# A change to a kernel

A Trainium2 kernel in raw Bass. Each change is traced through the code before it is run; then its result is given, and at the end why.

## The inputs

From the reference program:

~~~python
kernel_name = 'mk_seq_postln_d4_jaxref_r8_2ce64b'
~~~

The reference program's inputs, by name, type and shape:

~~~text
L0_attn_query: float32 [1, 2048, 128]
L0_attn_Wq: float32 [128, 128]
L0_attn_bq: float32 [128]
L0_attn_Wk: float32 [128, 128]
L0_attn_bk: float32 [128]
L0_attn_Wv: float32 [128, 128]
L0_attn_bv: float32 [128]
L0_attn_Wo: float32 [128, 128]
L0_attn_bo: float32 [128]
L0_ffn_router_w: float32 [8, 128]
L0_ffn_router_b: float32 [8]
L0_ffn_w1: float32 [8, 1024, 128]
L0_ffn_b1: float32 [8, 1024]
L0_ffn_w2: float32 [8, 128, 512]
L0_ffn_b2: float32 [8, 128]
L1_attn_Wq: float32 [128, 128]
L1_attn_bq: float32 [128]
L1_attn_Wk: float32 [128, 128]
L1_attn_bk: float32 [128]
L1_attn_Wv: float32 [128, 128]
L1_attn_bv: float32 [128]
L1_attn_Wo: float32 [128, 128]
L1_attn_bo: float32 [128]
L1_attn_decay_param: float32 []
L1_ffn_w1_w: float32 [512, 128]
L1_ffn_w1_s: float32 [512]
L1_ffn_w2_w: float32 [512, 128]
L1_ffn_w2_s: float32 [512]
L1_ffn_h1_w: float32 [512, 512]
L1_ffn_h1_s: float32 [512]
L1_ffn_h2_w: float32 [512, 512]
L1_ffn_h2_s: float32 [512]
L1_ffn_w3_w: float32 [128, 512]
L1_ffn_w3_s: float32 [128]
L2_attn_W_in: float32 [128, 256]
L2_attn_conv_x_w: float32 [4, 1, 128]
L2_attn_conv_x_b: float32 [128]
L2_attn_conv_z_w: float32 [4, 1, 128]
L2_attn_conv_z_b: float32 [128]
L2_attn_W_xdbl: float32 [128, 96]
L2_attn_W_dt: float32 [64, 128]
L2_attn_inv_dt: float32 [128]
L2_attn_D: float32 [128]
L2_attn_W_out: float32 [256, 128]
L2_attn_b_out: float32 [128]
L2_ffn_wqkv: float32 [2, 128, 1536]
L2_ffn_q_scale: float32 [2, 64]
L2_ffn_k_scale: float32 [2, 64]
L2_ffn_wo: float32 [2, 512, 128]
L2_ffn_ln_g: float32 [2, 128]
L2_ffn_ln_b: float32 [2, 128]
L2_ffn_w1: float32 [2, 128, 682]
L2_ffn_b1: float32 [2, 682]
L2_ffn_w2: float32 [2, 341, 128]
L2_ffn_b2: float32 [2, 128]
L3_attn_scaling: float32 [64]
L3_attn_qkv_w: float32 [1536, 128]
L3_attn_qkv_b: float32 [1536]
L3_attn_o_w: float32 [128, 1024]
L3_attn_o_b: float32 [128]
L3_ffn_w1_w: float32 [512, 128]
L3_ffn_w1_s: float32 [512]
L3_ffn_w2_w: float32 [512, 128]
L3_ffn_w2_s: float32 [512]
L3_ffn_h1_w: float32 [512, 512]
L3_ffn_h1_s: float32 [512]
L3_ffn_h2_w: float32 [512, 512]
L3_ffn_h2_s: float32 [512]
L3_ffn_w3_w: float32 [128, 512]
L3_ffn_w3_s: float32 [128]
~~~

## The kernel

This version passes the check below. Parts that the changes do not touch are left out, as marked.

~~~python
from contextlib import ExitStack
import numpy as np
import concourse.bass as bass
from concourse import mybir
F32 = mybir.dt.float32
BF16 = mybir.dt.bfloat16
F16 = mybir.dt.float16
I32 = mybir.dt.int32
U32 = mybir.dt.uint32
ALU = mybir.AluOpType
ACT = mybir.ActivationFunctionType
AX = mybir.AxisListType
T, P, NT, NB = 2048, 128, 16, 4
# ... lines 14 to 38 left out
        self.sem, self.base = sem, base
    def __call__(self, n):
        return self.sem, self.base + n
class Core:
# ... lines 43 to 47 left out
        self.X = sb("X", [P, NT, P])
# ... lines 49 to 61 left out
        self.PS = ctx.enter_context(nc.psum_tensor("PS", [P, 8, 512], F32))
# ... lines 63 to 65 left out
    def counter(self, name, n):
        if name not in self.sems:
            if self.retired:
                self.sems[name], self.raised[name] = self.retired.pop()
            else:
                self.sems[name], self.raised[name] = self.ctx.enter_context(self.nc.semaphore("s_" + name)), 0
        base = self.raised[name]
        self.raised[name] = base + n
        return Signal(self.sems[name], base)
# ... lines 75 to 80 left out
    def cb(self, name, a=0, b=None, p0=0, p1=P):
        o, w = BOFF[name]
        return self.CBB[p0:p1, o + a:o + (w if b is None else b)]
# ... lines 84 to 86 left out
    def bank(self, b, n=512, p0=0, p1=P):
# ... lines 88 to 100 left out
        self.cb, self.x, self.w2, self.cb2, self.cbb, self.wout, self.f1w, self.l2w, self.l3w, self.f3w = (
            k.counter("ld_" + n, 16) for n in names)
# ... lines 103 to 106 left out
        e.dma_start(k.CB[:, 0:c1], A["cb"][:, 0:c1]).then_inc(self.cb.sem, 16)
# ... lines 108 to 112 left out
        e.dma_start(k.CB[:, c1:], A["cb"][:, c1:]).then_inc(self.cb2.sem, 16)
# ... lines 114 to 203 left out
class LayerNorm:
    STEPS = 13
# ... lines 206 to 232 left out
    def dve_scale(self, e, b):
        k, n = self.k, self.group
        b0 = b + 1 - n
        at = self.STEPS * (b0 // n)
# ... lines 237 to 239 left out
        at = rsqrt(k, e, rs, var, 4 * n, b0 * 4, self.step, at + 1)
# ... lines 241 to 260 left out
class L0Attention:
# ... lines 262 to 267 left out
        tiles = lambda ap: ap.rearrange("p (t f) -> p t f", t=NT)
# ... lines 269 to 276 left out
        self.QT, self.CQT = wk(o, 2048), wk(o + 2048, 2048)
# ... lines 278 to 304 left out
        self.at = k.counter("l0_at", 4)
# ... lines 306 to 312 left out
        k, PS = self.k, self.k.PS
# ... lines 314 to 370 left out
        k, PS, c = self.k, self.k.PS, self.k.c
# ... lines 372 to 404 left out
    def dve(self, e):
        k, PS, c = self.k, self.k.PS, self.k.c
        self.xt.dve(e)
        for t in range(NT + 1):
            u = t - 1
            if t < NT:
                bk, sm = (2, 3, 0, 1)[t % 4], self.SM[t % 2]
# ... lines 412 to 445 left out
        for t in range(NT + 1):
            if t < NT:
                nb = self.NUM[t % 3]
                for i in range(2):
                    n, half = 2 * t + i, nb[:, 144 * i:144 * i + 144]
                    e.wait_ge(*self.sine(n + 1))
                    e.scalar_tensor_tensor(out=half, in0=PS[:, 2 + n % 4, 144:288], scalar=c("cos", t, t + 1), in1=half, op0=ALU.mult, op1=ALU.add).then_inc(self.cosine.sem)
            if t:
                u = t - 1
                n2 = self.NUM[u % 3].rearrange("p (b f) -> p b f", b=2)
                den, nv = n2[:, :, 128:144], n2[:, :, 0:128].rearrange("p b (h d) -> p b h d", d=8)
# ... lines 457 to 481 left out
class Experts:
# ... lines 483 to 510 left out
        self.bias = k.counter("moe_biases", 2)
        self.zero = k.counter("moe_gates_zero", 1)
        self.logit = k.counter("moe_logits", 1)
        self.top = k.counter("moe_top", 46)
# ... lines 515 to 534 left out
        for src, o, n in ((W0[:, x * 1024:(x + 1) * 1024], 0, 256), (W0[:, 8192 + x * 512:8192 + (x + 1) * 512], 1024, 128)):
            yield src[:, part * n:(part + 1) * n], slice(o + part * n, o + (part + 1) * n)
    def pe(self, e):
        k, PS = self.k, self.k.PS
# ... lines 539 to 552 left out
        def first(i):
# ... lines 554 to 559 left out
            for half in range(2):
                bk, o = (i % 2, kb * 128) if not half else (2 + i % 3, 512 + kb * 128)
# ... lines 562 to 671 left out
        k, PS, c = self.k, self.k.PS, self.k.c
# ... lines 673 to 706 left out
    def gates(self, e):
        k, PS, c, top = self.k, self.k.PS, self.k.c, self.top
# ... lines 709 to 734 left out
        e.tensor_tensor(G, G, O1, ALU.add).then_inc(top.sem)
        e.wait_ge(*self.zero(1))
        e.wait_ge(*top(41))
        e.tensor_copy(GP[:, :, 0:8], G).then_inc(top.sem)
        e.wait_ge(*top(42))
        e.tensor_tensor(RG, G, GP[:, :, 0:8], ALU.subtract).then_inc(top.sem)
        e.wait_ge(*top(43))
        e.tensor_copy(GP[:, :, 32:40], RG).then_inc(top.sem)
        e.wait_ge(*top(44))
        e.tensor_tensor(RG, RG, GP[:, :, 32:40], ALU.subtract).then_inc(top.sem)
        e.wait_ge(*top(45))
        e.tensor_copy(GP[:, :, 64:72], RG).then_inc(top.sem)
    def pool(self, e):
        self.begin.meet(e)
        e.memset(self.GP, 0.0).then_inc(self.zero.sem)
# ... lines 750 to 755 left out
class DecayAttention:
# ... lines 757 to 762 left out
        tiles = lambda ap: ap.rearrange("p (t f) -> p t f", t=NT)
        self.w = k.W2[:, 520:1032]
        self.QT, self.KT = wk(0, 2048), wk(2048, 2048)
# ... lines 766 to 792 left out
    def pe(self, e):
        k, PS, w = self.k, self.k.PS, self.w
# ... lines 795 to 824 left out
        for b in range(NB + 1):
            if b < NB:
# ... lines 827 to 830 left out
                for j in range(4):
                    s_ = slice((4 * b + j) * 128, (4 * b + j + 1) * 128)
                    i = e.matmul(PS[:, 6 + b % 2, j * 128:(j + 1) * 128], self.KT[:, s_], self.QT[:, s_], start=True, stop=True)
# ... lines 834 to 855 left out
    def act(self, e):
# ... lines 857 to 861 left out
        e.activation(SC[:, 2:3], SC[:, 1:2], ACT.Exp).then_inc(self.dexp.sem)
# ... lines 863 to 865 left out
        e.activation(self.DT, c("expn"), ACT.Exp, scale=la).then_inc(self.dexp.sem)
        e.activation(self.DROW, c("trow"), ACT.Exp, scale=la).then_inc(self.dexp.sem)
        e.activation(SC[:, 6:7], c("scol"), ACT.Exp, scale=la).then_inc(self.dexp.sem)
        e.wait_ge(*self.dec(6))
        e.activation(SC[:, 7:8], SC[:, 9:10], ACT.Exp).then_inc(self.dexp.sem)
        for b in range(NB):
            tb = self.TM[b]
            e.wait_ge(*self.qk(5 * b + self.KNEG))
            e.activation(tb, tb, ACT.Exp).then_inc(self.kexp.sem)
        for p in range(8):
            tb = self.TM[p % 4]
            e.wait_ge(*self.kvs(3 * p + self.KN))
            e.activation(tb[:, 256:512], tb[:, 256:512], ACT.Exp).then_inc(self.kvexp.sem)
        for b in range(NB):
            e.wait_ge(*self.outs(b + 1))
            e.activation(self.OT[:, b * 512:(b + 1) * 512], k.bank(2 + b), ACT.Copy).then_inc(self.ot.sem)
        for b in range(NB):
            self.ln.act(e, b)
    def dve(self, e):
        k, PS, c, SC = self.k, self.k.PS, self.k.c, self.SC
# ... lines 886 to 901 left out
        for b in range(NB):
            s_, tb, at = slice(b * 512, (b + 1) * 512), self.TM[b], 5 * b
            e.wait_ge(*self.proj(2 * b + 1))
            e.tensor_scalar(self.QT[:, s_], k.bank(2 + 2 * b % 4), c("l1bq"), None, ALU.add).then_inc(self.qk.sem)
            if not b:
                e.wait_ge(*self.dexp(4))
            e.wait_ge(*self.qk(at + self.Q))
            e.tensor_tensor(self.QDT[:, s_].rearrange("p (c n) -> p c n", n=128), self.QT[:, s_].rearrange("p (c n) -> p c n", n=128),
                            self.DROW.unsqueeze(1).broadcast_to([P, 4, 128]), ALU.mult).then_inc(self.qk.sem)
            e.wait_ge(*self.proj(2 * b + 2))
            e.tensor_scalar(tb, k.bank(3 + 2 * b % 4), c("l1bk"), 0.0, ALU.add, ALU.min).then_inc(self.qk.sem)
            e.tensor_scalar(self.KT[:, s_], k.bank(3 + 2 * b % 4), c("l1bk"), 0.0, ALU.add, ALU.max).then_inc(self.qk.sem)
            e.wait_ge(*self.kexp(b + 1))
            e.wait_ge(*self.qk(at + self.KPOS))
            e.tensor_tensor(self.KT[:, s_], self.KT[:, s_], tb, ALU.add).then_inc(self.qk.sem)
        two = lambda ap: ap.rearrange("p (t f) -> p t f", t=2)
        bias = c("l1bkv").rearrange("p (s f) -> p s f", s=2)
        for p in range(10):
            if p < 8:
# ... lines 921 to 927 left out
                e.tensor_tensor(two(tb[:, 0:256]), p4[:, :, 0, :], bias[:, 0:1, :].broadcast_to([P, 2, 128]), ALU.add).then_inc(self.kvs.sem)
                e.tensor_tensor(self.V[:, 2 * p:2 * p + 2, :], p4[:, :, 1, :], bias[:, 1:2, :].broadcast_to([P, 2, 128]), ALU.add).then_inc(self.kvs.sem)
# ... lines 930 to 940 left out
            if p >= 2:
# ... lines 942 to 945 left out
                for j in range(2):
                    t = 2 * u + j
                    src = PS[:, u % 2, j * 128:(j + 1) * 128]
                    if t == 0:
                        e.tensor_copy(self.MS[:, 1, :], src).then_inc(self.state.sem)
                    elif t < NT - 1:
                        e.wait_ge(*self.state(t))
                        e.scalar_tensor_tensor(out=self.MS[:, t + 1, :], in0=self.MS[:, t, :], scalar=SC[:, 7:8], in1=src, op0=ALU.mult, op1=ALU.add).then_inc(self.state.sem)
        for b in range(NB):
# ... lines 955 to 957 left out
            e.tensor_tensor(four(self.PT[b % 2]), four(k.bank(6 + b % 2)), self.DT.unsqueeze(1).broadcast_to([P, 4, 128]), ALU.mult).then_inc(self.prob.sem)
# ... lines 959 to 962 left out
    def pool(self, e):
        k = self.k
        self.begin.meet(e)
        e.tensor_tensor(k.X[:, :, :], k.X[:, :, :], k.c("l1bo").unsqueeze(1).broadcast_to([P, NT, P]), ALU.add).then_inc(self.biased.sem)
class Ternary:
# ... lines 968 to 990 left out
    def pe(self, e):
        k, PS = self.k, self.k.PS
# ... lines 993 to 995 left out
        for n in range(32):
            b, ob, half = n // 8, n // 2 % 4, n % 2
            s_, o = slice(b * 512, (b + 1) * 512), half * 512 + ob * 128
# ... lines 999 to 1006 left out
        for n in range(32):
            layer, b, ob = n // 16, n // 4 % 4, n % 4
            s_ = slice(b * 512, (b + 1) * 512)
            wl, src = (self.h1, self.H1) if not layer else (self.h2, self.H2)
# ... lines 1011 to 1017 left out
            for kb in range(4):
                i = e.matmul(k.bank(2 + (n + 2) % 6), wl[:, kb, ob * 128:(ob + 1) * 128], src[:, kb, s_], start=kb == 0, stop=kb == 3)
# ... lines 1020 to 1029 left out
    def act(self, e):
# ... lines 1031 to 1034 left out
        for i in range(4):
            q = slice(i * 256, (i + 1) * 256)
            e.activation(self.WP[0][:, q], self.W[:, q], ACT.Copy).then_inc(self.wh.sem)
        for b in range(NB):
            s_ = slice(b * 512, (b + 1) * 512)
            self.xt.ready(e, b)
            e.activation(self.XP[0][:, s_], k.XT[:, s_], ACT.Copy).then_inc(self.xh.sem)
        for n in range(16):
# ... lines 1043 to 1046 left out
            e.activation(self.S1[n % 3], k.bank(2 + 2 * n % 6), ACT.Silu, scale=c(f + "s1", ob, ob + 1)).then_inc(self.silu.sem)
        for n in range(32):
            layer, b, ob = n // 16, n // 4 % 4, n % 4
            s_ = slice(b * 512, (b + 1) * 512)
            dst, sc = (self.H2, "h1") if not layer else (self.H1, "h2")
            e.wait_ge(*self.mid(n + 1))
            e.activation(dst[:, ob, s_], k.bank(2 + (n + 2) % 6), ACT.Gelu, scale=c(f + sc, ob, ob + 1)).then_inc(self.gelu.sem)
        for b in range(NB):
            self.ln.act(e, b)
    def dve(self, e):
        k, PS, c, f = self.k, self.k.PS, self.k.c, self.f
        self.xt.dve(e)
        self.begin.meet(e)
        for i in range(4):
            q = slice(i * 256, (i + 1) * 256)
            e.wait_ge(*self.wh(i + 1))
            e.tensor_tensor(self.WP[1][:, q], self.W[:, q], self.WP[0][:, q], ALU.subtract).then_inc(self.wl.sem)
        for b in range(NB):
            s_ = slice(b * 512, (b + 1) * 512)
# ... lines 1066 to 1072 left out
        for b in range(NB):
# ... lines 1074 to 1076 left out
            e.tensor_tensor(k.XB[:, :, :], four(PS[:, 2 + (b + 4) % 6, :]), c(f + "s3").unsqueeze(1).broadcast_to([P, 4, P]), ALU.mult).then_inc(self.scaled.sem)
# ... lines 1078 to 1081 left out
class Mamba:
    def __init__(self, k, ld, rows):
# ... lines 1084 to 1103 left out
        self.zero = k.counter("mb_zero", 5)
# ... lines 1105 to 1134 left out
    def pe(self, e):
        k, PS = self.k, self.k.PS
# ... lines 1137 to 1142 left out
        for b in range(NB + 1):
# ... lines 1144 to 1152 left out
            if b:
                u = b - 1
                s_ = slice(u * 512, (u + 1) * 512)
# ... lines 1156 to 1197 left out
        for b in range(NB):
# ... lines 1199 to 1205 left out
            for j in range(4):
                s_ = slice((4 * b + j) * 128, (4 * b + j + 1) * 128)
# ... lines 1208 to 1226 left out
    def rows_b(self, e, n, b):
# ... lines 1228 to 1230 left out
        e.matmul(self.k.bank(i % 2), self.k.cb("selB", n * 128, (n + 1) * 128), self.SPL[:, b * 512:(b + 1) * 512], start=True, stop=True).then_inc(self.selB.sem)
    def rows_c(self, e, n, b):
# ... lines 1233 to 1238 left out
        e.matmul(self.k.bank(2 + i % 2), self.k.cb("selC", n * 128, (n + 1) * 128), self.SPL[:, b * 512:(b + 1) * 512], start=True, stop=True).then_inc(self.selC.sem)
# ... lines 1240 to 1242 left out
    def act(self, e):
        k, c, PS = self.k, self.k.c, self.k.PS
        self.xt.act(e)
        self.begin.meet(e)
        for b in range(NB):
            e.wait_ge(*self.proj(b + 1))
            e.activation(self.PX[:, 1 + b * 512:1 + (b + 1) * 512], k.bank(2 + b), ACT.Copy).then_inc(self.xz.sem)
        n = 4
        for b in range(NB + 2):
            if b < NB:
                s_ = slice(b * 512, (b + 1) * 512)
                e.wait_ge(*self.conv(4 * b + 4))
                e.activation(self.U[:, s_], self.TMP[:, s_], ACT.Silu, bias=c("cxb")).then_inc(self.u.sem)
                e.wait_ge(*self.proj(5 + b))
                e.activation(self.PZ[:, 1 + b * 512:1 + (b + 1) * 512], k.bank(2 + n % 4), ACT.Copy).then_inc(self.xz.sem)
                n += 1
            if 1 <= b < NB + 1:
                u = b - 1
                s_ = slice(u * 512, (u + 1) * 512)
                e.wait_ge(*self.low(2 * u + 1))
                e.activation(self.LOW[0:64, s_], PS[0:64, 2 + n % 4, :], ACT.Copy).then_inc(self.part.sem)
                n += 1
                e.wait_ge(*self.low(2 * u + 2))
                e.activation(self.SPL[0:32, s_], PS[0:32, 2 + n % 4, :], ACT.Copy).then_inc(self.part.sem)
                n += 1
                e.wait_ge(*self.rem(u + 1))
                e.activation(self.SPL[32:64, s_], self.REM[0:32, s_], ACT.Copy).then_inc(self.part.sem)
                e.wait_ge(*self.part(4 * u + self.MD))
                e.activation(self.MID[0:32, s_], self.SPL[32:64, s_], ACT.Copy).then_inc(self.part.sem)
            if b >= 2:
                s_ = slice((b - 2) * 512, (b - 1) * 512)
                e.wait_ge(*self.rem2(b - 1))
                e.activation(self.SPL[64:96, s_], self.REM[0:32, s_], ACT.Copy).then_inc(self.part3.sem)
        e.wait_ge(*self.zero(5))
        for b in range(NB):
            e.wait_ge(*self.dt(b + 1))
            e.activation(self.E1[:, b * 512:(b + 1) * 512], k.bank(2 + b), ACT.Abs, bias=self.inv2).then_inc(self.dabs.sem)
        e.wait_ge(*self.dabs(4))
        e.activation(self.E1, self.E1, ACT.Exp, scale=-1.0).then_inc(self.dexp.sem)
        e.wait_ge(*self.dexp(1))
        for b in range(NB):
            s_ = slice(b * 512, (b + 1) * 512)
            e.activation(self.E2[:, s_], self.E1[:, s_], ACT.Ln, bias=c("ones", 0, 1)).then_inc(self.dln.sem)
# ... lines 1286 to 1294 left out
        e.activation(self.ZS, self.ZS, ACT.Silu, bias=c("czb")).then_inc(self.zs.sem)
        for b in range(NB):
            self.ln.act(e, b)
    def decay_of(self, e, n):
# ... lines 1299 to 1302 left out
        e.activation(self.DA[n % 2], self.DE, ACT.Exp, scale=-float(n + 1)).then_inc(self.decay.sem)
    def copy_c(self, e, n, b):
# ... lines 1305 to 1308 left out
        e.activation(self.CS[i % 4], self.k.bank(2 + i % 2), ACT.Copy).then_inc(self.cs.sem)
    def dve(self, e):
        k, c, PS = self.k, self.k.c, self.k.PS
        self.xt.dve(e)
        self.begin.meet(e)
        for src in (self.PX, self.PZ):
            e.memset(src[:, 0:1], 0.0).then_inc(self.zero.sem)
            e.memset(src[:, 2049:2051], 0.0).then_inc(self.zero.sem)
        e.tensor_scalar(self.inv2, c("invdt"), 2.0, None, ALU.mult).then_inc(self.zero.sem)
        e.wait_ge(*self.zero(4))
        for b in range(NB + 2):
# ... lines 1320 to 1322 left out
            if 1 <= b < NB + 1:
                u = b - 1
                s_ = slice(u * 512, (u + 1) * 512)
# ... lines 1326 to 1328 left out
            if b >= 2:
                u = b - 2
                s_ = slice(u * 512, (u + 1) * 512)
                e.wait_ge(*self.part(4 * u + self.PM))
                e.tensor_tensor(self.REM[0:32, s_], self.REM[0:32, s_], self.MID[0:32, s_], ALU.subtract).then_inc(self.rem2.sem)
        e.wait_ge(*self.zero(5))
# ... lines 1335 to 1339 left out
        for b in range(NB):
            s_ = slice(b * 512, (b + 1) * 512)
# ... lines 1342 to 1364 left out
        for b in range(NB):
            s_ = slice(b * 512, (b + 1) * 512)
# ... lines 1367 to 1371 left out
    def taps(self, e, dst, src, a, n, w, js, done, at):
        c = self.k.c
        for j in js:
            if not j:
                e.tensor_scalar(dst, src[:, a:a + n], c(w, 0, 1), None, ALU.mult).then_inc(done.sem)
            else:
                e.wait_ge(*done(at + j))
                e.scalar_tensor_tensor(out=dst, in0=src[:, a + j:a + j + n], scalar=c(w, j, j + 1), in1=dst, op0=ALU.mult, op1=ALU.add).then_inc(done.sem)
    def scale_in(self, e, n, b):
        i, s_ = 4 * n + b, slice(b * 512, (b + 1) * 512)
# ... lines 1382 to 1385 left out
    def pool(self, e):
# ... lines 1387 to 1390 left out
        e.tensor_tensor(k.X[:, :, :], k.X[:, :, :], k.c("bout").unsqueeze(1).broadcast_to([P, NT, P]), ALU.add).then_inc(self.biased.sem)
        for n in range(16):
            e.wait_ge(*self.scan(n + 1))
            for b in range(NB):
                i, s_ = 4 * n + b, slice(b * 512, (b + 1) * 512)
# ... lines 1396 to 1398 left out
class LocalAttention:
    STEPS = 15
    def __init__(self, k, ld, l):
        self.k, self.ld, self.l, self.begin = k, ld, l, Barrier(k)
        o0 = l * 3114
        self.wqkv = k.W0[:, o0:o0 + 1536]
        self.wo = k.W0[:, o0 + 1536:o0 + 2048].rearrange("p (k f) -> p k f", k=4)
        at = [0]
        def take(n):
            at[0] += n
            return k.wk(at[0] - n, n)
        heads = lambda ap, h: ap.rearrange("p (h n) -> p h n", h=h)
        self.CT = take(2048).rearrange("p (t s d) -> p t s d", t=NT, s=2)
        self.SN = take(2048).rearrange("p (t s d) -> p t s d", t=NT, s=2)
        self.QK = [take(1024) for _ in range(2)]
        self.RO = [take(1024) for _ in range(2)]
# ... lines 1415 to 1421 stand in the diff
        self.SS, self.RS = take(32)[:, 0:16], take(32)[:, 0:16]
# ... lines 1423 to 1429 stand in the diff
        self.vproj = k.counter("la_v_proj", 16)
        self.qk = k.counter("la_qk", 16)
        self.v = k.counter("la_v", 16)
        self.sq = k.counter("la_squares", 16)
        self.step = k.counter("la_norm_steps", 16 * self.STEPS)
# ... lines 1435 to 1441 stand in the diff
        self.rden = k.counter("la_rden", 16)
        self.prob = k.counter("la_probs", 32)
        self.ptr = k.counter("la_probs_turned", 32)
        self.ptr2 = k.counter("la_probs_turned_before", 30)
        self.pt = k.counter("la_probs_copied", 62)
        self.pv = k.counter("la_outputs", 16)
# ... lines 1448 to 1459 stand in the diff
            if i < NT:
                self.pe_project(e, i)
            if 4 <= i < NT + 4:
                self.pe_turn_probs(e, i - 4, 0)
            if i < NT:
                self.pe_values(e, i)
            if 4 <= i < NT + 4:
                self.pe_turn_probs(e, i - 4, 1)
            if 2 <= i < NT + 2:
                self.pe_scores(e, i - 2, 0)
# ... lines 1470 to 1483 left out
    def pe_project(self, e, t):
        k = self.k
        s_ = slice(t * 128, (t + 1) * 128)
# ... lines 1487 to 1494 left out
    def pe_values(self, e, t):
        k = self.k
        if t >= 5:
            e.wait_ge(*self.ott(t - 4))
        elif t >= 2:
            e.wait_ge(*self.v(t - 1))
        e.matmul(k.bank(6 + (t + 1) % 2), k.XT[:, t * 128:(t + 1) * 128], self.wqkv[:, 1024:1536], start=True, stop=True).then_inc(self.vproj.sem)
    def pe_turn_heads(self, e, t):
        k = self.k
        e.wait_ge(*self.rot(t + 1))
# ... lines 1505 to 1511 stand in the diff
    def turned(self, t, hg):
# ... lines 1513 to 1521 stand in the diff
            e.wait_ge(*self.exp(2 * t - 1))
        elif t >= 2:
# ... lines 1524 to 1536 stand in the diff
        px, bk = self.PX[t % 2], 2 + 2 * hg
        e.wait_ge(*self.prob(2 * t + hg + 1))
        if t + 1 + hg >= NT:
            e.wait_ge(*self.pt(self.turned(t - 1, hg)))
# ... lines 1541 to 1547 stand in the diff
        if t:
            for i in range(4):
                m = e.matmul(PS[64:128, bk + 1, i * 64:(i + 1) * 64], px[:, hg * 4 + i, 0:64], k.eye[:, 0:64], start=True, stop=True)
            m.then_inc(self.ptr2.sem)
    def pe_weigh(self, e, i):
        k, PS, t = self.k, self.k.PS, i - 4
        bk, v, before = 6 + i % 2, self.VV[t % 6], self.VV[(t - 1) % 6]
        if i >= 5:
            e.wait_ge(*self.added(i - 4))
        else:
            e.wait_ge(*self.v(4))
        for j in range(4):
            if j % 2 == 0:
                e.wait_ge(*self.pt(self.turned(t, j // 2)))
            for q in range(2):
                h = 2 * j + q
                m = e.matmul(PS[64 * q:64 * q + 64, bk, j * 128:(j + 1) * 128], v[:, h, :], self.PT[:, h, 0:128], start=True, stop=True)
            if t:
                for q in range(2):
                    h = 2 * j + q
                    m = e.matmul(PS[64 * q:64 * q + 64, bk, j * 128:j * 128 + 64], before[:, h, :], self.PT[:, h, 128:192], start=False, stop=True, skip_group_check=True)
        m.then_inc(self.pv.sem)
# ... lines 1570 to 1576 stand in the diff
            if 4 <= i:
                self.act_turn_probs(e, i - 4, 0)
            if i < NT:
                self.act_values(e, i)
            if 4 <= i:
                self.act_turn_probs(e, i - 4, 1)
            if 2 <= i < NT + 2:
                self.act_exp(e, i - 2, 0)
            if 4 <= i:
                self.act_weigh(e, i)
            if i < NT:
# ... lines 1588 to 1592 left out
    def act_project(self, e, t):
# ... lines 1594 to 1597 left out
        e.activation(self.QK[t % 2].rearrange("p (b n) -> p b n", b=2), self.k.PS[:, 0:2, :], ACT.Copy).then_inc(self.qk.sem)
    def act_values(self, e, t):
        if t >= 6:
            e.wait_ge(*self.pv(t - 4))
        e.wait_ge(*self.vproj(t + 1))
        e.activation(self.VV[t % 6], self.k.PS[:, 6 + (t + 1) % 2, :].rearrange("p (h d) -> p h d", h=8), ACT.Copy).then_inc(self.v.sem)
    def act_squares(self, e, t):
        if t >= 2:
            e.wait_ge(*self.turn(t - 1))
        e.wait_ge(*self.qk(t + 1))
        e.activation(self.RO[t % 2], self.QK[t % 2], ACT.Square).then_inc(self.sq.sem)
    def act_turn_heads(self, e, t):
        k = self.k
        if t >= 2:
# ... lines 1612 to 1621 stand in the diff
            e.wait_ge(*self.ptr(2 * (t - 1)))
            if t >= 3:
# ... lines 1624 to 1631 stand in the diff
        if t and not hg:
            e.wait_ge(*self.pv(t))
        e.wait_ge(*self.ptr(2 * t + hg + 1))
        e.activation(self.PT[:, hs, 0:128], k.bank(bk).rearrange("p (h n) -> p h n", h=4), ACT.Copy).then_inc(self.pt.sem)
        if t:
            e.wait_ge(*self.ptr2(2 * (t - 1) + hg + 1))
            e.activation(self.PT[64:128, hs, 128:192], k.PS[64:128, bk + 1, 0:256].rearrange("p (h n) -> p h n", h=4), ACT.Copy).then_inc(self.pt.sem)
    def act_weigh(self, e, i):
        t = i - 4
        if t:
            e.wait_ge(*self.out(t))
        e.wait_ge(*self.pv(t + 1))
        e.activation(self.OTT, self.k.bank(6 + i % 2), ACT.Copy).then_inc(self.ott.sem)
# ... lines 1645 to 1652 stand in the diff
        e.wait_ge(*self.table(8))
        if self.kept:
            e.wait_ge(*self.kept(16))
        for i in range(NT + 5):
            if 5 <= i:
                t = i - 5
                e.wait_ge(*self.out(t + 1))
                e.tensor_tensor(k.X[:, t, :], k.X[:, t, :], k.bank(6 + i % 2, 128), ALU.add).then_inc(self.added.sem)
            if 1 <= i <= NT:
                self.dve_normalise(e, i - 1)
            if 3 <= i < NT + 3:
                den = self.DEN[(i - 3) % 2]
                e.wait_ge(*self.exp(2 * (i - 3) + 2))
                e.reciprocal(den[:, 1, :], den[:, 0, :]).then_inc(self.rden.sem)
# ... lines 1667 to 1675 left out
    def dve_normalise(self, e, t):
        k, qk, ro, step = self.k, self.QK[t % 2], self.RO[t % 2], self.step
        at = self.STEPS * t
        e.wait_ge(*self.sq(t + 1))
        if t:
            e.wait_ge(*step(at))
        e.tensor_reduce(self.SS, ro.rearrange("p (h d) -> p h d", h=16), AX.X, ALU.add).then_inc(step.sem)
        e.wait_ge(*step(at + 1))
        e.tensor_scalar(self.SS, self.SS, 1e-24, None, ALU.max).then_inc(step.sem)
        at = rsqrt(k, e, self.RS, self.SS, 16, 32, step, at + 2)
        q4 = qk.rearrange("p (h d) -> p h d", h=16)
        e.wait_ge(*step(at))
        e.tensor_tensor(q4, q4, self.RS.unsqueeze(2).broadcast_to([P, 16, 64]), ALU.mult).then_inc(step.sem)
        e.wait_ge(*step(at + 1))
        four_ = lambda ap: ap.rearrange("p (s h d) -> p s h d", s=2, h=8)
        e.tensor_tensor(four_(ro), four_(qk), self.CT[:, t, :, :].unsqueeze(2).broadcast_to([P, 2, 8, 64]), ALU.mult).then_inc(step.sem)
    def dve_top(self, e, t, hg):
        lo = 0 if t else 64
        src = self.k.PS[:, 2 * hg:2 * hg + 2, 0:384].rearrange("p b (h n) -> p b h n", h=2)[:, :, :, lo:192]
# ... lines 1695 to 1701 stand in the diff
        tab = k.W1[:, 2560:5632].rearrange("p (s c t d) -> p s c t d", s=2, c=3, t=NT)
        e.wait_ge(*self.ld.l3w(16))
        for s in range(2):
            for hf in range(2):
                a, oh = self.l * 128 + s * 64 + hf * 32, 1 - hf
                scale = k.c("qks", a, a + 32).unsqueeze(1).broadcast_to([P, NT, 32])
                e.tensor_tensor(self.CT[:, :, s, hf * 32:hf * 32 + 32], tab[:, s, 0, :, :], scale, ALU.mult).then_inc(self.table.sem)
                e.tensor_tensor(self.SN[:, :, s, oh * 32:oh * 32 + 32], tab[:, s, 2 if oh == 0 else 1, :, :], scale, ALU.mult).then_inc(self.table.sem)
        e.wait_ge(*self.table(8))
        for i in range(1, NT + 3):
            if i <= NT:
# ... lines 1713 to 1718 left out
                for hf in range(2):
                    e.tensor_tensor(p5[:, :, :, hf, :], q5[:, :, :, 1 - hf, :],
                                    self.SN[:, t, :, hf * 32:hf * 32 + 32].unsqueeze(2).broadcast_to([P, 2, 8, 32]), ALU.mult).then_inc(self.sin.sem)
            if 3 <= i:
                t = i - 3
                px, den, lo = self.PX[t % 2], self.DEN[t % 2], 0 if t else 64
                e.wait_ge(*self.rden(t + 1))
                for hg in range(2):
                    hs = slice(hg * 4, hg * 4 + 4)
                    e.tensor_tensor(px[:, hs, lo:192], px[:, hs, lo:192], den[:, 1, hs].unsqueeze(2).broadcast_to([P, 4, 192 - lo]), ALU.mult).then_inc(self.prob.sem)
class LocalFeedForward:
# ... lines 1730 to 1760 left out
    def pe(self, e):
        k, PS = self.k, self.k.PS
# ... lines 1763 to 1777 left out
        for b in range(NB):
            s_ = slice(b * 512, (b + 1) * 512)
            e.wait_ge(*(self.hodd if b % 2 else self.heven)(b // 2 + 1))
            for kb, (off, w_) in enumerate(BLK3):
# ... lines 1782 to 1784 left out
                e.matmul(k.bank(self.bank_of(2 * n), p1=w_), self.w1[:, HID2 + off:HID2 + off + w_], self.HN[:, s_], start=True, stop=True).then_inc(self.gate.sem)
                if n >= 2:
                    e.wait_ge(*self.gated(n - 1))
                e.matmul(k.bank(self.bank_of(2 * n + 1), p1=w_), self.w1[:, off:off + w_], self.HN[:, s_], start=True, stop=True).then_inc(self.value.sem)
# ... lines 1789 to 1795 left out
    def act(self, e):
# ... lines 1797 to 1803 left out
        for b in (1, 3):
            for j in range(4):
                i = 4 * b + j
                m = e.activation(self.YF[:, b, j, :], k.PS[:, 2 + b, j * 128:(j + 1) * 128], ACT.Identity, scale=rs[:, i:i + 1], bias=off[:, i:i + 1])
            m.then_inc(self.odd.sem)
        for b in (0, 2):
            e.wait_ge(*self.turn(b + 1))
            e.activation(self.HN[:, b * 512:(b + 1) * 512], k.bank(6), ACT.Identity, scale=c("lg", l, l + 1), bias=c("lb", l, l + 1)).then_inc(self.heven.sem)
        for n in range(12):
# ... lines 1813 to 1817 left out
            e.activation(self.GE[n % 3][0:w_, :], k.bank(self.bank_of(2 * n), p1=w_), ACT.Gelu, bias=c("fb1", l * 6 + 3 + kb, l * 6 + 4 + kb, p1=w_)).then_inc(self.gelu.sem)
# ... lines 1819 to 1821 left out
    def dve(self, e):
        k, c, l, nr, PS = self.k, self.k.c, self.l, self.k.NR, self.k.PS
# ... lines 1824 to 1837 left out
        at = rsqrt(k, e, rs, var, 16, 0, self.step, 1)
        e.wait_ge(*self.step(at))
# ... lines 1840 to 1848 left out
        for b in range(NB):
            if b >= 2:
                e.wait_ge(*self.out(b - 1))
            for kb, (off, w_) in enumerate(BLK3):
# ... lines 1853 to 1855 left out
                e.scalar_tensor_tensor(out=self.FH[b % 2][0:w_, kb, :], in0=k.bank(self.bank_of(2 * n + 1), p1=w_), scalar=c("fb1", l * 6 + kb, l * 6 + kb + 1, p1=w_), in1=self.GE[n % 3][0:w_, :], op0=ALU.add, op1=ALU.mult).then_inc(self.gated.sem)
# ... lines 1857 to 1859 left out
            pv = four(PS[:, b % 2, :])
            if self.ln:
                self.ln.dve(e, b, pv)
            else:
                xs = k.X[:, 4 * b:4 * b + 4, :]
                e.tensor_tensor(xs, pv, xs, ALU.add).then_inc(self.added.sem)
    def pool(self, e):
# ... lines 1867 to 1872 left out
        if self.l:
            e.wait_ge(*self.kept(16))
            e.tensor_tensor(k.X[:, :, :], k.X[:, :, :], self.X5.rearrange("p (t f) -> p t f", t=NT), ALU.add).then_inc(self.summed.sem)
            e.wait_ge(*self.summed(1))
        row = k.c("fb2", self.l * 128, (self.l + 1) * 128)
        e.tensor_tensor(k.X[:, :, :], k.X[:, :, :], row.unsqueeze(1).broadcast_to([P, NT, P]), ALU.add).then_inc(self.biased.sem)
class LastConstants:
    def __init__(self, k, ld):
# ... lines 1881 to 1883 left out
        self.scale = self.SC[:, 5:6]
# ... lines 1885 to 1887 left out
    def act(self, e):
        SC = self.SC
        e.wait_ge(*self.onvector(3))
        e.activation(SC[:, 2:3], SC[:, 1:2], ACT.Exp).then_inc(self.onscalar.sem)
# ... lines 1892 to 1899 left out
    def pool(self, e):
        k, SC, done = self.k, self.SC, self.onpool
        heads = lambda ap: ap.rearrange("p (h d) -> p h d", d=64)
        e.wait_ge(*self.ld.l3w(16))
        e.tensor_copy(self.WK2.rearrange("p (h a d) -> p h a d", a=2, d=64), heads(self.wkv[:, 0:256]).unsqueeze(2).broadcast_to([P, 4, 2, 64])).then_inc(done.sem)
# ... lines 1905 to 1910 left out
        e.tensor_scalar(self.scale, SC[:, 4:5], 8.0 * 1.442695041, None, ALU.mult).then_inc(done.sem)
        qb = k.c("qb").rearrange("p (h i) -> p h i", i=2)
        e.wait_ge(*done(4))
        e.tensor_scalar(self.QBS[0:64, 0:8], qb[0:64, :, 0], self.scale[0:64, :], None, ALU.mult).then_inc(done.sem)
        e.wait_ge(*done(5))
        e.tensor_scalar(self.QBS[64:128, 0:8], qb[64:128, :, 1], self.scale[64:128, :], None, ALU.mult).then_inc(done.sem)
class Attention:
# ... lines 1918 to 1923 left out
    def __init__(self, k, ld, const, rows):
# ... lines 1925 to 1928 left out
        heads = lambda ap: ap.bitcast(F16).rearrange("p (g n) -> p g n", g=4)
        pair = lambda ap: ap.rearrange("p (a i n) -> p a i n", a=2, i=2)
        self.KH, self.KL = heads(wk(0, 4096)), heads(wk(4096, 4096))
# ... lines 1932 to 1947 left out
        self.NM = [k.NR[:, 1, 128 + i * 4:132 + i * 4].bitcast(BF16).rearrange("p (t h) -> p t h", h=2) for i in range(2)]
# ... lines 1949 to 1963 left out
        self.top = k.counter("l3_row_max", 32)
        self.row = k.counter("l3_max_rows", 32)
# ... lines 1966 to 1968 left out
        self.pv = k.counter("l3_pv", 512)
# ... lines 1970 to 1973 left out
        self.den = k.counter("l3_denominators", 32)
# ... lines 1975 to 2059 left out
    def pe_max(self, e, ji, u):
# ... lines 2061 to 2064 left out
        q, ts_, ks = self.QH[ji % 3], slice(t * 128, (t + 1) * 128), slice(n * 512, (n + 1) * 512)
# ... lines 2066 to 2073 left out
    def pe_row(self, e, ji):
        k, PS = self.k, self.k.PS
        e.wait_ge(*self.top(ji + 1))
# ... lines 2077 to 2082 left out
        for t in range(4):
            for i in range(2):
                m = e.matmul(PS[64 * i:64 * i + 64, 5, t * 128:(t + 1) * 128], self.NM[ji % 2][:, t, i:i + 1].broadcast_to([P, 64]), k.cb("identb"), start=True, stop=True)
        m.then_inc(self.row.sem)
    def pe_scores(self, e, ji, kt):
        k, g = self.k, self.JOBS[ji][1] // 2
        s_, n = slice(kt * 128, (kt + 1) * 128), 16 * ji + kt
        qh, ql, mx = self.QH[ji % 3], self.QL[ji % 3], self.MX[ji % 2]
        if not kt:
# ... lines 2092 to 2096 left out
        for j, (keys, queries) in enumerate(parts):
            for i in range(2):
                own = slice(64 * i, 64 * i + 64)
                m = e.matmul(k.bank(2 * (kt % 2) + i), keys[own, :], queries[own, :], start=j == 0, stop=j == 3)
        m.then_inc(self.score.sem)
    def pe_weigh(self, e, ji, kt):
        k, g = self.k, self.JOBS[ji][1] // 2
        if ji and not kt:
            e.wait_ge(*self.ou(ji))
        e.wait_ge(*self.exp(16 * ji + kt + 1))
        for i in range(2):
            m = e.matmul(k.PS[64 * i:64 * i + 64, 4, :], self.V[:, kt, g, :], self.PTB[kt // 2 % 2][:, kt % 2, i, :], start=kt == 0, stop=kt == NT - 1)
        m.then_inc(self.pv.sem)
    def pe_sum(self, e, ji):
# ... lines 2111 to 2120 left out
        m.then_inc(self.den.sem)
    def pe_products(self, e, b):
        PS = self.k.PS
# ... lines 2124 to 2130 left out
        PS = self.k.PS
# ... lines 2132 to 2168 left out
    def act_keys(self, e, n):
        k, c, g, b, bk = self.k, self.k.c, n // 4, n % 4, n % 4
        s_ = slice(b * 512, (b + 1) * 512)
        e.wait_ge(*self.kproj(n + 1))
        e.activation(self.KH[:, g, s_], k.bank(bk), ACT.Identity, bias=c("kb", g, g + 1)).then_inc(self.khigh.sem)
    def act_project(self, e, ji):
# ... lines 2175 to 2180 left out
        e.activation(self.QH[ji % 3], k.bank(5), ACT.Identity, scale=self.const.scale, bias=self.const.QBS[:, p:p + 1]).then_inc(self.qhigh.sem)
        e.activation(self.QF[ji % 2], k.bank(5), ACT.Identity, scale=self.const.scale, bias=self.const.QBS[:, p:p + 1]).then_inc(self.qf.sem)
    def act_row(self, e, ji):
# ... lines 2184 to 2186 left out
        e.activation(self.MX[ji % 2], self.k.bank(5), ACT.Copy).then_inc(self.rows.sem)
    def act_exp(self, e, ji, kt):
        n = 16 * ji + kt
        if n >= 4:
            e.wait_ge(*self.pv(n - 3))
            if kt % 2 == 0:
# ... lines 2193 to 2195 left out
        e.activation(self.PTB[kt // 2 % 2][:, kt % 2, :, :], self.k.PS[:, 2 * (kt % 2):2 * (kt % 2) + 2, :], ACT.Exp, scale=1.0 / 64).then_inc(self.exp.sem)
    def act_output(self, e, ji):
        if ji:
            e.wait_ge(*self.ot(ji))
        e.wait_ge(*self.pv(16 * ji + 16))
        e.activation(self.OU, self.k.bank(4), ACT.Copy).then_inc(self.ou.sem)
    def act_denominators(self, e, ji):
        e.wait_ge(*self.den(ji + 1))
        if ji:
            e.wait_ge(*self.dstored(16 * ji))
        e.activation(self.DN, self.k.bank(5), ACT.Copy).then_inc(self.dcopy.sem)
    def sp(self, e):
        for ji in range(31):
# ... lines 2209 to 2219 left out
            for i in range(2):
                e.dma_start(self.RC[64 * i:64 * i + 64, :], self.rdens[i:i + 1, :].broadcast_to([64, 512])).then_inc(self.rwide.sem, 16)
# ... lines 2222 to 2265 left out
    def dve_keys(self, e, n):
        k, g, b, bk = self.k, n // 4, n % 4, n % 4
        e.wait_ge(*self.khigh(n + 1))
        s_ = slice(b * 512, (b + 1) * 512)
        e.scalar_tensor_tensor(out=self.KL[:, g, s_], in0=k.bank(bk), scalar=k.c("kb", g, g + 1), in1=self.KH[:, g, s_], op0=ALU.add, op1=ALU.subtract).then_inc(self.klow.sem)
    def dve_values(self, e, t):
        k, n = self.k, 16 + t
        heads = lambda ap: ap.rearrange("p (g d) -> p g d", g=4)
        e.wait_ge(*self.vproj(t + 1))
        e.tensor_tensor(self.V[:, t, :, :], heads(k.bank(n % 4, 256)), heads(k.c("vb")), ALU.add).then_inc(self.v.sem)
# ... lines 2276 to 2280 left out
    def dve_max(self, e, ji, u):
        if ji >= 32:
            return
        if not u and ji >= 2:
            e.wait_ge(*self.top(ji - 1))
        e.wait_ge(*self.maxs(16 * ji + u + 1))
        e.tensor_reduce(self.PM[ji % 2][:, u // 4, :, u % 4], self.k.PS[:, 6:8, :], AX.X, ALU.max).then_inc(self.maxes.sem)
    def dve_top(self, e, ji):
# ... lines 2289 to 2291 left out
        e.tensor_reduce(self.NM[ji % 2], self.PM[ji % 2], AX.X, ALU.max, negate=True).then_inc(self.top.sem)
    def dve_sum(self, e, ji, g):
# ... lines 2294 to 2296 left out
        if not g and ji >= 2:
            e.wait_ge(*self.den(ji - 1))
# ... lines 2299 to 2314 left out
    def dve_last_invert(self, e):
        e.wait_ge(*self.den(32))
# ... lines 2317 to 2320 left out
    def pool(self, e):
# ... lines 2322 to 2324 left out
        e.tensor_tensor(k.X[:, :, :], k.X[:, :, :], k.c("ob").unsqueeze(1).broadcast_to([P, NT, P]), ALU.add).then_inc(self.biased.sem)
# ... lines 2326 to 2332 left out
    def pool_sum(self, e, ji, g):
# ... lines 2334 to 2336 left out
        if not g and ji >= 2:
            e.wait_ge(*self.den(ji - 1))
# ... lines 2339 to 2355 left out
def program(nc, A, out):
    ctx = ExitStack()
    with ctx:
# ... lines 2359 to 2381 left out
        def _(e):
# ... lines 2383 to 2391 left out
        def _(e):
# ... lines 2393 to 2395 left out
        def _(e):
# ... lines 2397 to 2399 left out
        def _(e):
# ... lines 2401 to 2403 left out
        def _(e):
# ... lines 2405 to 2419 left out
def lay_out(i):
# ... lines 2421 to 2475 left out
    for nm, o in (("selB", 0), ("selC", 16)):
# ... lines 2477 to 2502 left out
    half = np.arange(0, 64, 2, dtype=f)
# ... lines 2504 to 2523 left out
~~~

## The check

Each version is built for the chip and then run in the instruction-level simulator with its race detector on. The run must end, and the outputs must be finite and agree with the reference within bounds. A version can fail by a data race, a semaphore race, a deadlock, NaN or inf, wrong values, a read of memory that it has not written, or a refusal by the build. The simulator fills memory that was never written with NaN and refuses most reads of bytes that still belong to an earlier tile.

## Change 1, to the kernel above

~~~diff
--- before.py
+++ after.py
@@ -1415,7 +1415,7 @@
         self.PB = take(1024)
         self.VV = [heads(take(512), 8) for _ in range(6)]
         self.QT = [heads(take(512), 4) for _ in range(2)]
-        self.KZ = [heads(take(1024), 8) for _ in range(3)]
+        self.KT = take(4 * 576).rearrange("p (j n) -> p j n", j=4)
         self.PX = [heads(take(1536), 8) for _ in range(2)]
         self.PT = heads(take(1536), 8)
         self.OTT = take(512)
@@ -1423,7 +1423,7 @@
         self.NM = [take(8) for _ in range(2)]
         self.DEN = [heads(take(16), 2) for _ in range(2)]
         self.kept = k.counter("x_kept", 16) if l == 0 else None
-        self.zero = k.counter("la_zero", 5)
+        self.zero = k.counter("la_zero", 2)
         self.table = k.counter("la_tables", 8)
         self.xt = ShiftedTranspose(k)
         self.proj = k.counter("la_qk_proj", 16)
@@ -1435,7 +1435,8 @@
         self.sin = k.counter("la_sines", 32)
         self.rot = k.counter("la_rotated", 16)
         self.turn = k.counter("la_heads", 16)
-        self.heads = k.counter("la_heads_copied", 48)
+        self.heads = k.counter("la_heads_copied", 32)
+        self.wrapped = k.counter("la_keys_before_ring", 3)
         self.sim = k.counter("la_scores", 32)
         self.top = k.counter("la_row_max", 32)
         self.exp = k.counter("la_exp", 32)
@@ -1448,12 +1449,11 @@
         self.ott = k.counter("la_outputs_copied", 16)
         self.out = k.counter("la_products", 16)
         self.added = k.counter("la_added", 16)
-    HQ, HK0, HK1 = range(1, 4)
     def pe(self, e):
         self.begin.meet(e)
         self.xt.pe(e)
         e.wait_ge(*self.ld.l2w(16))
-        e.wait_ge(*self.zero(5))
+        e.wait_ge(*self.zero(2))
         for i in range(NT + 5):
             if 5 <= i:
                 self.pe_output(e, i)
@@ -1505,7 +1505,7 @@
         if t >= 3:
             e.wait_ge(*self.pt(self.turned(t - 3, 1)))
         elif t:
-            e.wait_ge(*self.heads(3 * t))
+            e.wait_ge(*self.heads(2 * t))
         for j in range(8):
             m = e.transpose(k.PS[:, 4 + j // 4, (j % 4) * 128:(j % 4 + 1) * 128], self.RO[t % 2][:, j * 128:(j + 1) * 128], k.eye)
         m.then_inc(self.turn.sem)
@@ -1513,9 +1513,11 @@
         return 4 * t + 2 * hg if t else hg + 1
     def pe_scores(self, e, t, hg):
         k, PS = self.k, self.k.PS
-        q, z, before = self.QT[t % 2], self.KZ[t % 3], self.KZ[(t - 1) % 3]
+        q, at = self.QT[t % 2], t % 4 * 128
         lo, bk = 0 if t else 64, 2 * hg
-        e.wait_ge(*self.heads(3 * t + self.HK1))
+        e.wait_ge(*self.heads(2 * t + 2))
+        if t % 4 == 0 and t:
+            e.wait_ge(*self.wrapped(t // 4))
         if not hg and t + 2 < NT:
             e.wait_ge(*self.qk(t + 3))
         elif not hg:
@@ -1524,13 +1526,15 @@
             e.wait_ge(*self.pt(self.turned(t - 2, 0)))
         elif t:
             e.wait_ge(*self.exp(2))
-        for i in range(4):
-            h = hg * 4 + i
-            b_, c0 = bk + i // 2, (i % 2) * 192
-            e.matmul(PS[:, b_, c0 + lo:c0 + 192], k.cb("identb"), k.cb("maskS", lo, 192), start=True, stop=False)
-            if t:
-                e.matmul(PS[:, b_, c0:c0 + 64], q[:, h // 2, :], before[:, h, 64:128], start=False, stop=False)
-            m = e.matmul(PS[:, b_, c0 + 64:c0 + 192], q[:, h // 2, :], z[:, h, :], start=False, stop=True)
+        mask = lambda half: k.cb("maskS", lo, 192, p0=64 * half, p1=64 * half + 64).unsqueeze(1).broadcast_to([64, 2, 192 - lo])
+        for j in range(2):
+            for half in range(2):
+                b_ = bk + (half + j) % 2
+                e.matmul(PS[:, b_, 0:384].rearrange("p (h n) -> p h n", h=2)[:, :, lo:192], k.cb("identb", p0=64 * half, p1=64 * half + 64), mask(half), start=j == 0, stop=False)
+        for j in range(2):
+            for half in range(2):
+                own = slice(64 * half, 64 * half + 64)
+                m = e.matmul(PS[:, bk + half, j * 192 + lo:j * 192 + 192], q[own, 2 * hg + j, :], self.KT[own, 2 * hg + j, at + lo:at + 192], start=False, stop=True)
         m.then_inc(self.sim.sem)
     def pe_turn_probs(self, e, t, hg):
         k, PS = self.k, self.k.PS
@@ -1541,7 +1545,9 @@
         elif not hg:
             e.wait_ge(*self.exp(2 * t + 4))
         else:
-            e.wait_ge(*self.heads(3 * t + 9))
+            e.wait_ge(*self.heads(2 * t + 6))
+            if t % 4 == 1:
+                e.wait_ge(*self.wrapped(t // 4 + 1))
         for i in range(4):
             m = e.transpose(PS[:, bk, i * 128:(i + 1) * 128], px[:, hg * 4 + i, 64:192], k.eye)
         m.then_inc(self.ptr.sem)
@@ -1570,7 +1576,7 @@
     def act(self, e):
         self.begin.meet(e)
         self.xt.act(e)
-        e.wait_ge(*self.zero(5))
+        e.wait_ge(*self.zero(2))
         for i in range(NT + 4):
             if i < NT:
                 self.act_project(e, i)
@@ -1612,10 +1618,10 @@
             e.wait_ge(*self.sim(2 * (t - 1)))
         e.wait_ge(*self.turn(t + 1))
         e.activation(self.QT[t % 2], k.PS[:, 4, :].rearrange("p (h n) -> p h n", h=4), ACT.Copy).then_inc(self.heads.sem)
-        pv = k.PS[:, 5, :].rearrange("p (h n) -> p h n", h=4)
-        z = self.KZ[t % 3].rearrange("p (h a) n -> p h a n", a=2)
-        e.activation(z[0:64, :, 0, :], pv[0:64, :, :], ACT.Copy).then_inc(self.heads.sem)
-        e.activation(z[64:128, :, 1, :], pv[64:128, :, :], ACT.Copy).then_inc(self.heads.sem)
+        kt = k.PS[:, 5, :].rearrange("p (h n) -> p h n", h=4)
+        e.activation(self.KT[:, :, 64 + t % 4 * 128:192 + t % 4 * 128], kt, ACT.Copy).then_inc(self.heads.sem)
+        if t % 4 == 3 and t + 1 < NT:
+            e.activation(self.KT[:, :, 0:64], kt[:, :, 64:128], ACT.Copy).then_inc(self.wrapped.sem)
     def act_exp(self, e, t, hg):
         nm, px, den, lo = self.NM[t % 2], self.PX[t % 2], self.DEN[t % 2], 0 if t else 64
         if t >= 2 and not hg:
@@ -1624,8 +1630,8 @@
                 e.wait_ge(*self.ptr2(2 * (t - 2)))
         e.wait_ge(*self.top(2 * t + hg + 1))
         for i in range(4):
-            h, c0 = hg * 4 + i, (i % 2) * 192
-            m = e.activation(px[:, h, lo:192], self.k.PS[:, 2 * hg + i // 2, c0 + lo:c0 + 192], ACT.Exp, bias=nm[:, h:h + 1], scale=1.0, accum_out=den[:, 0, h:h + 1])
+            h, c0 = hg * 4 + i, (i // 2) * 192
+            m = e.activation(px[:, h, lo:192], self.k.PS[:, 2 * hg + i % 2, c0 + lo:c0 + 192], ACT.Exp, bias=nm[:, h:h + 1], scale=1.0, accum_out=den[:, 0, h:h + 1])
         m.then_inc(self.exp.sem)
     def act_turn_probs(self, e, t, hg):
         k, hs, bk = self.k, slice(hg * 4, hg * 4 + 4), 2 + 2 * hg
@@ -1645,8 +1651,6 @@
     def dve(self, e):
         k = self.k
         self.begin.meet(e)
-        for z in self.KZ:
-            e.memset(z[:, :, :], 0.0).then_inc(self.zero.sem)
         e.memset(self.PT[0:64, :, 128:192], 0.0).then_inc(self.zero.sem)
         e.memset(k.XT[64:128, 0:1], 0.0).then_inc(self.zero.sem)
         self.xt.dve(e)
@@ -1695,7 +1699,7 @@
         if t >= 2:
             e.wait_ge(*self.exp(2 * (t - 2) + hg + 1))
         e.wait_ge(*self.sim(2 * t + hg + 1))
-        e.tensor_reduce(self.NM[t % 2][:, hg * 4:hg * 4 + 4], src, AX.X, ALU.max, negate=True).then_inc(self.top.sem)
+        e.tensor_reduce(self.NM[t % 2][:, hg * 4:hg * 4 + 4].rearrange("p (h b) -> p b h", b=2), src, AX.X, ALU.max, negate=True).then_inc(self.top.sem)
     def pool(self, e):
         k = self.k
         self.begin.meet(e)
~~~

### Trace

1. The diff, in order:
 - `KZ` (3 × 1024 words) becomes `KT`, 4 × 576 = 2304 words viewed as [P, 4, 576].
 - `zero` goes from 5 to 2.
 - `heads` goes from 48 to 32, and a new counter `wrapped` of 3 is added.
 - `HQ, HK0, HK1` go, and the PE and ACT waits become `zero(2)`.
 - `pe_turn_heads` waits `heads(2 * t)` for t = 1, 2.
 - `pe_scores` gets new waits, 64-row mask matmuls and 64-row score matmuls into banks 2hg and 2hg+1.
 - `pe_turn_probs` waits `heads(2 * t + 6)`, plus `wrapped(t // 4 + 1)` when t % 4 == 1.
 - `act_turn_heads` makes one key copy, plus a wrap copy.
 - `act_exp` changes its bank and column choice.
 - The DVE loses the three KZ memsets.
 - `dve_top` writes NM in a permuted view.

2. Space and zeroing. The arena use shrinks by 768 words. Two increments of `zero` remain, one on PT's lower half and one on `k.XT[64:128, 0:1]`, and both waits ask for 2. The KZ memsets existed for the zero halves of each head, and the new matmuls contract only the 64 rows of `own`, so no zeros are needed. This closes.

3. Does every KT read have a writer? Tile t is written at columns 64 + (t%4)·128 up to 192 + (t%4)·128, and scores read at+lo to at+192.
 - t = 0: lo = 64, so 64:192 is read, which is exactly tile 0.
 - t = 1: 128:320 is read, which is the last 64 keys of tile 0 and then tile 1.
 - t = 3: 384:576 is read, which is the end of tile 2 and then tile 3.
 - t = 4: 0:192 is read. Columns 0:64 come from the wrap copy made at tile 3 from `kt[:, :, 64:128]`, and 64:192 is tile 4.
 `heads(2 * t + 2)` covers tile t and the earlier ones. `wrapped(t // 4)` asks for 1, 2, 3 at t = 4, 8, 12, after the copies at tiles 3, 7, 11. All of it is written first.

4. Can ACT overwrite ring columns still being read? `act_turn_heads(t)` with t ≥ 2 waits `sim(2 * (t - 1))`, which means scores through tile t-2 are complete. The write of tile t replaces tile t-4, whose readers are scores t-4 and t-3. The wrap copy at t = 7 replaces columns read by scores 4, and the wait is sim(12), tiles 0 to 5. Closed by that wait.

5. Are the heads placed consistently? Head hg·4+i has j = i // 2 and half = i % 2. The PE puts it in bank 2hg+half at column j·192. `act_exp` reads bank 2hg + i%2, column (i//2)·192. `dve_top` reduces [p, b, h] and writes NM through `"p (h b) -> p b h"`, so bank b, column h lands at 2h+b. The three agree.

6. Does the mask accumulate properly? For hg = 0:
 - j = 0, half 0 starts bank 0.
 - j = 0, half 1 starts bank 1.
 - j = 1, half 0 adds into bank 1.
 - j = 1, half 1 adds into bank 0.
 Each bank gets one start and both halves of identity times mask over all addressed columns. The scores then add with start=False. Numerically this is right.

7. Those matmuls use rows 0-63 and rows 64-127 on the same bank back to back, for example (rows 64-127, bank 1) then (rows 0-63, bank 1). The Trainium skill's PSUM page says that two TensorE writes from different row tiles into one bank × quadrant can collide. Nothing printed separates them by a semaphore. This stays a possible fault, dependent on whether the race detector models concurrent row tiles.

8. Bank 5 now has an extra reader, the wrap copy. `pe_turn_probs(t, 1)` writes banks 4 and 5 after tile t+2's heads. That needs the wrap copy of tile t+2 finished when (t+2) % 4 == 3, i.e. t % 4 == 1.
 - t = 1: `heads(8)` covers tiles 0 to 3, and `wrapped(1)` is raised at tile 3.
 - t = 5: `heads(16)` and `wrapped(2)`, raised at tile 7.
 - t = 9: `heads(24)` and `wrapped(3)`, raised at tile 11.
 The later `pe_turn_heads(t+3)` follows on the same in-order TensorE queue. These trips close.

9. What happens on the last such trip, t = 13, hg = 1? The first branch is `if t + 1 + hg >= NT`, and 13 + 1 + 1 = 15 is below 16, so it is not taken. `elif not hg` is false. The else branch runs: `heads(2 * t + 6)` = heads(32), which equals the total of 32. Then 13 % 4 == 1, so `wrapped(13 // 4 + 1)` = wrapped(4).

10. Who raises the fourth `wrapped`? The only increment sits under `if t % 4 == 3 and t + 1 < NT`. Tiles 3, 7 and 11 pass, and tile 15 gives 16 < 16, false. The total is 3, matching `k.counter("la_keys_before_ring", 3)`. `Signal.__call__` returns `base + n`, so the PE waits for base + 4 while the semaphore ends at base + 3.

11. Could a later user of that semaphore supply the missing increment? A second LocalAttention with the same name gets base 3 higher and raises it only in its own `act_turn_heads`. ACT in this phase must first pass `ptr(2 * t + hg + 1)` for t = 13, hg = 1, i.e. ptr(28). That increment is issued by the PE after the blocked wait. ACT therefore stops in `act_turn_probs(13, 1)` and cannot reach a later layer. The cycle does not open.

12. Is the trip reached? PE loop index i = 17 satisfies 4 ≤ i < 20 and calls `pe_turn_probs(e, 13, 1)`. Every earlier wait traced is met by counts that exist, so the PE arrives there and stays.

13. Weighing. The hang at t = 13 is certain on every schedule, in the first LocalAttention that runs. The row-tile adjacency of step 7 comes earlier in time, but its report depends on the detector. Space, head order, ring reuse and zeroing hold. The forecast is a deadlock, with PE waiting for a fourth `wrapped` and ACT waiting on `ptr`.

Verdict before the run: it deadlocks (chance of passing: 3 in 100).

### Result

The version failed with a data race.

~~~text
PsumBankConflict: PSUM bank conflict (core 0): PE WRITE(PS) and the earlier PE WRITE(PS) both use PSUM bank 1, partitions 0-31, and nothing orders them: the earlier instruction is PE instruction #2162 and engine PE is only synchronized with PE instructions through #2159. PSUM collision: two Tensor Engine matmuls from different row tiles (stationary operands at SBUF partitions 64 and 0, tiling mode 64x128) write the same PSUM bank quadrant (partitions 0-127 and 0-127) without ordering. The PE array runs different row tiles of one tiling mode concurrently; on trn2 this is NRT error 1004 (PSUM_COLLISION) at 4 or more fp32 columns per matmul and silently wrong sums at 1-2 columns.
Prior Instruction I-3593 :  PE Matmult out=[dt.float32@PS_set+576:[[4096, 128], [192, 2], [1, 128]]] in=[dt.bfloat16@CBB_set+348352:[[5440, 64], [0, 2], [1, 128]], dt.bfloat16@CBB_set+348160:[[5440, 64], [1, 128]]] start_tensor_calc=True stop_tensor_calc=False tile_size=(64, 128) tile_position=(64, 0) 
Current Instruction I-3594 :  PE Matmult out=[dt.float32@PS_set+576:[[4096, 128], [192, 2], [1, 128]]] in=[dt.bfloat16@CBB_set+192:[[5440, 64], [0, 2], [1, 128]], dt.bfloat16@CBB_set:[[5440, 64], [1, 128]]] start_tensor_calc=False stop_tensor_calc=False tile_size=(64, 128) tile_position=(0, 0) 
~~~

## Trying a fix

Step 7 found this fault: #2162 is the mask matmul from rows 64-127 into bank 1, and I-3594 is the one from rows 0-63. Full-height masks are needed, leaving each bank one row tile. Steps 9 and 10's fourth `wrapped` wait goes too.

~~~diff
--- before.py
+++ after.py
@@ -1527,10 +1527,7 @@
         elif t:
             e.wait_ge(*self.exp(2))
-        mask = lambda half: k.cb("maskS", lo, 192, p0=64 * half, p1=64 * half + 64).unsqueeze(1).broadcast_to([64, 2, 192 - lo])
         for j in range(2):
             for half in range(2):
-                b_ = bk + (half + j) % 2
-                e.matmul(PS[:, b_, 0:384].rearrange("p (h n) -> p h n", h=2)[:, :, lo:192], k.cb("identb", p0=64 * half, p1=64 * half + 64), mask(half), start=j == 0, stop=False)
-        for j in range(2):
+                e.matmul(PS[:, bk + half, j * 192 + lo:j * 192 + 192], k.cb("identb"), k.cb("maskS", lo, 192), start=True, stop=False)
             for half in range(2):
                 own = slice(64 * half, 64 * half + 64)
@@ -1547,5 +1544,5 @@
         else:
             e.wait_ge(*self.heads(2 * t + 6))
-            if t % 4 == 1:
+            if t % 4 == 1 and t + 3 < NT:
                 e.wait_ge(*self.wrapped(t // 4 + 1))
         for i in range(4):
~~~

Every mask now uses all 128 rows, and each score bank receives one 64-row tile only. The second `start=True` clears bits of finished columns, not their data. The `wrapped` waits ask for 1, 2 and 3 at t = 1, 5 and 9, matching three increments. Two risks remain: the detector may object to the change between full and 64-row matmuls in one bank, and a fault behind the first may show. Counts and ring reuse trace cleanly, so passing is likely. Chance of passing: 82 in 100.

The patched version passed the check.

The run confirms that the two hunks together pass; the patched version was not run on a chip. Neither hunk was tested alone, so the hang that the `t + 3 < NT` hunk removes is shown by the code only. The patch cures the collision. It keeps the key ring and the 64-row score matmuls, and gives up the 64-row masks that cover two heads at once. Its masks use the whole array, which is another tiling mode than that of the scores, so no two row tiles of one mode write a score bank. "Full-height masks are needed" is too strong: semaphore waits wherever the row tile changes within a bank, between the masks and again before the scores, would also order them.

## Why change 1 failed

The rule comes from the message and the Trainium skill's PSUM page. TensorE writes from different row tiles of one tiling mode must not overlap in one PSUM bank and quadrant, and queue order does not separate them.

Before the change, mask and score matmuls all contracted 128 rows, with the zero halves of `KZ` keeping the heads apart, so no row tiles existed to collide.

A chip would be harmed: each write covers 2 × 128 = 256 fp32 columns, and the page measured error 1004 at four or more.

The trace in hindsight. Step 7 found the exact pair but left it as "a possible fault, dependent on whether the race detector models concurrent row tiles". Step 13 then put the hang first, and its forecast of a deadlock was false: the run ended with the race. The check has a race detector, and the skill page that step 7 cited reports this collision as measured. The order in step 6 shows the pair unseparated on the very first call, t = 0, while the hang needs t = 13. A fault in every call's fixed instruction order should have ranked first.

Step 12's "the PE arrives there and stays" is false for this run, which ended at t = 0. Step 7 also missed that the last two masks are followed by score matmuls of the opposite half in the same banks, the same hazard again (not run).

The second fault, steps 9 to 11, holds by the code, but no run shows that hang. The patched version does not have it, because its wait carries `t + 3 < NT`, false at t = 13.

To carry over. When a change splits a TensorE contraction into row tiles, list each matmul's row tile and PSUM bank in issue order. Two different row tiles of one tiling mode that write one bank quadrant without a wait between them can collide, and such a pair in the first iteration is met before a hang in a late one.
